# Log-distance MLP attention bias followed by per-position cross-head mixing

A Trainium2 kernel in raw Bass, and a series of changes to it. Each change is traced through the code, then its result is given.

The kernel walks eight regions of 128 query rows, with eight column blocks of 16 heads on the 128 partitions. GpSimd, helped by the vector engine in the later regions, builds normalised log distances, the scalar engine applies the hidden layer in a four-slot `hidden` ring, the tensor engine multiplies by `W2` into `bias`, and the vector engine adds bias and input into `y`. For the first four regions the columns from 512 on have distance zero, so the scalar engine adds a constant there. The tensor engine then mixes heads twice, once per column with the "b" matrices and once per row with the "a" matrices of the previous region, and the two results are summed in `mixed` and stored. Explicit semaphores with running counts order all engines and transfers, and row mixing of region k-1 is interleaved tile by tile with the bias of region k.

## The reference

~~~python
import numpy as np
import jax
import jax.numpy as jnp
def _softmax(x, axis=-1):
    return jax.nn.softmax(x, axis=axis)
def _gelu(x):
    return jax.nn.gelu(x, approximate=True)
def _silu(x):
    return jax.nn.silu(x)
def _sigmoid(x):
    return jax.nn.sigmoid(x)
def _layernorm(x, axis=-1, eps=1e-05):
    m = jnp.mean(x, axis=axis, keepdims=True)
    v = jnp.var(x, axis=axis, keepdims=True)
    return (x - m) / jnp.sqrt(v + eps)
def _scatter_add(tgt, idx, src, axis=0):
    return tgt.at[idx].add(src)
def _segment_sum(src, seg, n):
    return jax.ops.segment_sum(src, seg, n)
kernel_name = 'mk_conv_seq_d2_conv_nchw16_r2_356d16'
def setup_inputs(seed: int=0):
    np.random.seed(seed)
    _w = jnp.asarray
    def _rec_inputs():
        import jax
        import jax.numpy as jnp
        _gk = jax.random.key(seed)
        x = -7.109e-05 + 0.9999 * jax.random.normal(jax.random.fold_in(_gk, 1), (1, 16, 1024, 1024), jnp.float32)
        return x
    x = _rec_inputs()
    def _L0_conv_setup():
        import jax, jax.numpy as jnp
        import numpy as np
        EPS = 1e-06
        key = jax.random.key(seed)
        k0, k1, k2 = jax.random.split(key, 3)
        B, H, S, MW = (1, 16, 1024, 32)
        x = jax.random.normal(k0, (B, H, S, S), dtype=jnp.float32)
        W1 = jax.random.normal(k1, (1, MW), dtype=jnp.float32)
        b1 = jnp.zeros((MW,), dtype=jnp.float32)
        W2 = jax.random.normal(k2, (MW, H), dtype=jnp.float32) * (1.0 / np.sqrt(MW))
        b2 = jnp.zeros((H,), dtype=jnp.float32)
        c = jnp.float32(0.1)
        L_multiplier = jnp.float32(1.0)
        init_L = jnp.float32(512.0)
        return {'x': x, 'W1': W1, 'b1': b1, 'W2': W2, 'b2': b2, 'c': c, 'L_multiplier': L_multiplier, 'init_L': init_L}
    _L0_conv_all = _L0_conv_setup()
    _L0_conv_in = {k: v for k, v in _L0_conv_all.items() if k in ('W1', 'b1', 'W2', 'b2', 'c', 'L_multiplier', 'init_L')}
    del _L0_conv_all
    def _L1_conv_setup():
        import jax, jax.numpy as jnp
        import numpy as np
        B, N, T, S = (1, 16, 1024, 1024)
        G, I = (1, 2)
        M = N // G
        key = jax.random.key(seed)
        ks = jax.random.split(key, 8)
        return {'inputs': jax.random.normal(ks[0], (B, N, T, S), dtype=jnp.float32), 'qw1': jax.random.normal(ks[1], (B, T, G, I, M), dtype=jnp.float32) * 0.05, 'qw2': jax.random.normal(ks[2], (B, T, G, I, M), dtype=jnp.float32) * 0.05, 'kw1': jax.random.normal(ks[3], (B, S, G, I, M), dtype=jnp.float32) * 0.05, 'kw2': jax.random.normal(ks[4], (B, S, G, I, M), dtype=jnp.float32) * 0.05, 'qdd': jax.random.normal(ks[5], (B, T, G, M), dtype=jnp.float32) * 0.05, 'kdd': jax.random.normal(ks[6], (B, S, G, M), dtype=jnp.float32) * 0.05, 'w': jax.random.normal(ks[7], (G, M, M), dtype=jnp.float32) * 0.02}
    _L1_conv_all = _L1_conv_setup()
    _L1_conv_in = {k: v for k, v in _L1_conv_all.items() if k in ('qw1', 'qw2', 'kw1', 'kw2', 'qdd', 'kdd', 'w')}
    del _L1_conv_all
    return {'x': x, 'L0_conv_W1': _L0_conv_in['W1'], 'L0_conv_b1': _L0_conv_in['b1'], 'L0_conv_W2': _L0_conv_in['W2'], 'L0_conv_b2': _L0_conv_in['b2'], 'L0_conv_c': _L0_conv_in['c'], 'L0_conv_L_multiplier': _L0_conv_in['L_multiplier'], 'L0_conv_init_L': _L0_conv_in['init_L'], 'L1_conv_qw1': _L1_conv_in['qw1'], 'L1_conv_qw2': _L1_conv_in['qw2'], 'L1_conv_kw1': _L1_conv_in['kw1'], 'L1_conv_kw2': _L1_conv_in['kw2'], 'L1_conv_qdd': _L1_conv_in['qdd'], 'L1_conv_kdd': _L1_conv_in['kdd'], 'L1_conv_w': _L1_conv_in['w']}
def reference(x, L0_conv_W1, L0_conv_b1, L0_conv_W2, L0_conv_b2, L0_conv_c, L0_conv_L_multiplier, L0_conv_init_L, L1_conv_qw1, L1_conv_qw2, L1_conv_kw1, L1_conv_kw2, L1_conv_qdd, L1_conv_kdd, L1_conv_w):
    import jax
    import jax.numpy as jnp
    def _L0_conv_ref(x, W1, b1, W2, b2, c, L_multiplier, init_L):
        import jax, jax.numpy as jnp
        import numpy as np
        EPS = 1e-06
        S = x.shape[-1]
        idx = jnp.arange(S)
        rel = jnp.tril(idx[:, None] - idx[None, :]).astype(jnp.float32)
        threshold = jnp.abs(L_multiplier * init_L)
        pos = jnp.maximum(rel.max(axis=-1), threshold)[:, None]
        nd = jnp.log(jnp.abs(c * rel) + 1.0) / (jnp.log(jnp.abs(c * pos) + 1.0) + EPS)
        nd = nd.astype(x.dtype)
        h = jax.nn.relu(nd[..., None] * W1[0] + b1)
        bias = jnp.einsum('qkm,mh->qkh', h, W2) + b2
        return x + bias.transpose(2, 0, 1)[None]
    def _L1_conv_ref(inputs, qw1, qw2, kw1, kw2, qdd, kdd, w):
        import jax, jax.numpy as jnp
        import numpy as np
        B, N, T, S = (1, 16, 1024, 1024)
        G, I = (1, 2)
        M = N // G
        b, n, t, s = inputs.shape
        g, m = (w.shape[0], w.shape[1])
        x = inputs.reshape(b, g, m, t, s)
        wi = w + jnp.eye(m, dtype=w.dtype)
        ret = jnp.einsum('BGMTS,GMN->BGNTS', x, wi)
        hq = jnp.einsum('BGMTS,BTGIM->BGITS', x, qw1)
        ret = ret + jnp.einsum('BGITS,BTGIM->BGMTS', hq, qw2)
        hk = jnp.einsum('BGMTS,BSGIM->BGITS', x, kw1)
        ret = ret + jnp.einsum('BGITS,BSGIM->BGMTS', hk, kw2)
        ret = ret + jnp.einsum('BGMTS,BTGM->BGMTS', x, qdd)
        ret = ret + jnp.einsum('BGMTS,BSGM->BGMTS', x, kdd)
        return ret.reshape(b, n, t, s)
    def _gn(v, G=8, eps=1e-05):
        B_, C_, H_, W_ = v.shape
        g = v.reshape(B_, G, C_ // G, H_, W_)
        m = jnp.mean(g, axis=(2, 3, 4), keepdims=True)
        s = jnp.var(g, axis=(2, 3, 4), keepdims=True)
        return ((g - m) / jnp.sqrt(s + eps)).reshape(v.shape)
    def _ln_c(v, eps=1e-06):
        m = jnp.mean(v, axis=1, keepdims=True)
        s = jnp.var(v, axis=1, keepdims=True)
        return (v - m) / jnp.sqrt(s + eps)
    def _ln_t(v, eps=1e-05):
        m = jnp.mean(v, axis=-1, keepdims=True)
        s = jnp.var(v, axis=-1, keepdims=True)
        return (v - m) / jnp.sqrt(s + eps)
    def _to_tokens(v):
        B_, C_, H_, W_ = v.shape
        return v.reshape(B_, C_, H_ * W_).transpose(0, 2, 1)
    def _from_tokens(t, like):
        B_, C_, H_, W_ = like.shape
        return t.transpose(0, 2, 1).reshape(B_, C_, H_, W_)
    x = _L0_conv_ref(x, L0_conv_W1, L0_conv_b1, L0_conv_W2, L0_conv_b2, L0_conv_c, L0_conv_L_multiplier, L0_conv_init_L)
    x = _L1_conv_ref(x, L1_conv_qw1, L1_conv_qw2, L1_conv_kw1, L1_conv_kw2, L1_conv_qdd, L1_conv_kdd, L1_conv_w)
    return x
_drawn_inputs = setup_inputs
def setup_inputs(seed=0):
    import zlib
    import numpy as np
    out = dict(_drawn_inputs(seed))
    spreads = {'L0_conv_b1': (0.0, 0.1), 'L0_conv_b2': (0.0, 0.1)}
    factors = {'L1_conv_qw1': 4.033, 'L1_conv_qw2': 4.011, 'L1_conv_kw1': 3.98, 'L1_conv_kw2': 3.996}
    for name, (base, spread) in spreads.items():
        noise = np.random.default_rng([zlib.crc32(name.encode()), seed]).standard_normal(out[name].shape)
        drawn = base * np.exp(spread * noise) if base else spread * noise
        out[name] = jnp.asarray(drawn.astype(out[name].dtype))
    for name, factor in factors.items():
        out[name] = (out[name] * factor).astype(out[name].dtype)
    return out
~~~

## The kernel

This version passes the check below.

~~~python
import concourse.bass as bass
from concourse import mybir
F32 = mybir.dt.float32
ALU = mybir.AluOpType
ACT = mybir.ActivationFunctionType
P = 128
H = 16
S = 1024
BLOCKS = P // H
W = S // BLOCKS
REGIONS = S // W
HID = 32
SLOTS = P // HID
ROWS = 8
COLS = ROWS * W
BANK = 512
CHUNK = 32
CHUNKS = W // CHUNK
LAG = CHUNK // ROWS
CATCH_UP = (8, 10, 12, 15)
RING = 4
PAIRS = CHUNK // (2 * ROWS)
TILES = W // ROWS
HALF = REGIONS // 2
SETUP_TILES = 2
TABLE = S + W - 1
DMA = 16
PER_CHUNK = BLOCKS * DMA
EPS = 1e-6
def build(nc, x, W1, b1, W2, b2, c, L_mult, init_L, qw1, qw2, kw1, kw2, qdd, kdd, w, out):
    a_mats = nc.dram_tensor("a_mats", (REGIONS, CHUNKS, H, H * CHUNK), F32, kind="Internal").ap()
    b_mats = nc.dram_tensor("b_mats", (BLOCKS, CHUNKS, H, H * CHUNK), F32, kind="Internal").ap()
    from contextlib import ExitStack
    with ExitStack() as ctx:
        def sb(name, shape):
            return ctx.enter_context(nc.sbuf_tensor(name, shape, F32))
        def sem(name):
            return ctx.enter_context(nc.semaphore(name))
        y = sb("y", [P, W, W])
        mixed = sb("mixed", [P, W, W])
        mats = sb("mats", [P, 2, P, CHUNK])
        x_last = sb("x_last", [P, CHUNK, W])
        hidden = sb("hidden", [P, RING, COLS])
        log_table = sb("log_table", [P, TABLE])
        row_scale = sb("row_scale", [P, S])
        w2_blocks = sb("w2_blocks", [P, 2, P])
        ident = sb("ident", [P, P])
        w1_col = sb("w1_col", [P, 1])
        b1_col = sb("b1_col", [P, 1])
        b2_col = sb("b2_col", [P, 2])
        relu_b1 = sb("relu_b1", [P, 1])
        zero_col = sb("zero_col", [P, 1])
        slot_col = sb("slot_col", [P, 1])
        c_col = sb("c_col", [P, 1])
        thr_col = sb("thr_col", [P, 3])
        a_inputs = sb("a_inputs", [P, 896])
        spare_b = mixed[:].rearrange("p t s -> p (t s)")
        spare_a = x_last[:].rearrange("p t s -> p (t s)")
        comp = {"a": spare_a[:, 0:2048], "b": spare_b[:, 0:2048]}
        term = {"a": spare_a[:, 2048:4096], "b": spare_b[:, 2048:4096]}
        turned = {"a": term["a"], "b": spare_b[:, 4096:6144]}
        first = {"a": a_inputs[:, 0:256], "b": spare_b[:, 6144:6400]}
        second = {"a": a_inputs[:, 256:512], "b": spare_b[:, 6400:6656]}
        diag = {"a": a_inputs[:, 512:640], "b": spare_b[:, 6656:6784]}
        w_eye = a_inputs[:, 640:896]
        main = ctx.enter_context(nc.psum_tensor("main", [P, 2, COLS], F32))
        bias = ctx.enter_context(nc.psum_tensor("bias", [P, 2, COLS], F32))
        weights_in = {"a": sem("weights_in_a"), "b": sem("weights_in_b")}
        consts_in = sem("consts_in")
        w2_in = sem("w2_in")
        w1_in = sem("w1_in")
        b2_in = sem("b2_in")
        zeroed = sem("zeroed")
        mats_zeroed = sem("mats_zeroed")
        indices_made = sem("indices_made")
        ident_made = sem("ident_made")
        dve_step = sem("dve_step")
        logs_wanted = sem("logs_wanted")
        logs_made = sem("logs_made")
        tables_made = sem("tables_made")
        comp_made = sem("comp_made")
        a_transposed = sem("a_transposed")
        a_turned = sem("a_turned")
        b_mats_out = sem("b_mats_out")
        a_mats_out = sem("a_mats_out")
        relu_b1_made = sem("relu_b1_made")
        const_bias_made = sem("const_bias_made")
        const_bias_read = sem("const_bias_read")
        x_in = [sem(f"x_in{i}") for i in range(CHUNKS)]
        mats_in = [sem(f"mats_in{i}") for i in range(2)]
        nd_ready = sem("nd_ready")
        nd_dve_ready = sem("nd_dve_ready")
        hidden_ready = sem("hidden_ready")
        hidden_used = sem("hidden_used")
        y_ready = sem("y_ready")
        y_const_ready = sem("y_const_ready")
        main_ready = sem("main_ready")
        main_taken = sem("main_taken")
        out_done = sem("out_done")
        def region_tiles(k, T):
            return k * TILES + T
        def hidden_index(k, T, g, groups):
            if groups == 1:
                return k * TILES + T
            return (k - HALF) * (2 * TILES) + (HALF * TILES + g) + T * 2
        def hidden_slot(p, half, g, groups):
            return p * 2 + half if groups == 1 else 2 * half + g
        def nd_by_dve(T_half, g, groups):
            return groups == 2 and T_half == 1 and g == 1
        def nd_index(k, pair_of_tiles, T_half, g, groups):
            if groups == 1:
                return k * TILES + pair_of_tiles * 2 + T_half
            if nd_by_dve(T_half, g, groups):
                return (k - HALF) * (TILES // 2) + pair_of_tiles
            return (k - HALF) * (3 * TILES // 2) + pair_of_tiles * 3 + (HALF * TILES + 2 * T_half + g)
        def make_nd(eng, dst, t0, g):
            logs = log_table[:, bass.ds(t0 - SLOTS * W * g, ROWS)]
            scales = row_scale[:, bass.ds(t0, ROWS)]
            return eng.tensor_tensor(dst.rearrange("p (j s) -> p j s", j=ROWS),
                                     bass.AP(logs.tensor, logs.offset, [list(logs.ap[0]), [1, ROWS], [1, W]]),
                                     bass.AP(scales.tensor, scales.offset, [list(scales.ap[0]), [1, ROWS], [0, W]]),
                                     ALU.mult)
        def b_tile(k, T):
            return k * (2 * TILES) + (SETUP_TILES + T)
        def a_tile(k, T):
            return k * (2 * TILES) + (SETUP_TILES + TILES + T)
        def b_chunk(k, cc):
            return k * (2 * CHUNKS) + cc
        def a_chunk(k, cc):
            return k * (2 * CHUNKS) + (CHUNKS + cc)
        def tiles_before(chunk):
            return chunk * (2 * PAIRS) + SETUP_TILES
        def ring_use(chunk_of, k, cc):
            return k * CHUNKS + (chunk_of(0, cc) // 2 + 1)
        def wait(eng, semaphore, count):
            if not (isinstance(count, int) and count <= 0):
                eng.wait_ge(semaphore, count)
        def each_pair(eng, body, unrolled=False):
            if unrolled:
                for p in range(PAIRS):
                    body(p)
            else:
                with eng.Fori(0, PAIRS) as p:
                    body(p)
        def stages(eng, stage):
            stage(0, mix_a=False, groups=1)
            with eng.Fori(1, HALF) as k:
                stage(k, mix_a=True, groups=1)
            with eng.Fori(HALF, REGIONS) as k:
                stage(k, mix_a=True, groups=2)
            stage(REGIONS, mix_a=True, groups=0)
        def stage_steps(mix_a, groups):
            if not mix_a:
                return [(None, [T]) for T in range(TILES)]
            if not groups:
                return [(T, []) for T in range(TILES)]
            steps, done = [], 0
            for T in range(TILES):
                upto = T - LAG if T < TILES - len(CATCH_UP) else CATCH_UP[T - TILES + len(CATCH_UP)]
                steps.append((T, list(range(done, upto + 1))))
                done = max(done, upto + 1)
            steps += [(None, [T]) for T in range(done, TILES)]
            return steps
        low_half, high_half = slice(0, P // 2), slice(P // 2, P)
        def rows(tile, first_row, n):
            return tile[:, bass.ds(first_row, n), :].rearrange("p t s -> p (t s)")
        def slot_of(ring, slot):
            return ring[:, bass.ds(slot, 1), :].rearrange("p o c -> p (o c)")
        block = ctx.enter_context(nc.Block())
        @block.sync
        def _(sp):
            def load_compact(part, v1, v2, vd):
                for dst, src in ((first[part], v1), (second[part], v2)):
                    sp.dma_start(dst.rearrange("p (b i) -> p b i", b=BLOCKS),
                                 src.rearrange("o (b p) g i m -> p (o b) (g i m)", p=P)).then_inc(weights_in[part], DMA)
                sp.dma_start(diag[part].rearrange("p (b m) -> p b m", b=BLOCKS),
                             vd.rearrange("o (b p) g m -> p (o b) (g m)", p=P)).then_inc(weights_in[part], DMA)
            def load_biases():
                for q in range(SLOTS):
                    part = slice(HID * q, HID * (q + 1))
                    sp.dma_start(w1_col[part, :], W1.rearrange("o m -> m o")).then_inc(w1_in, DMA)
                    sp.dma_start(b1_col[part, :], b1.rearrange("(m o) -> m o", o=1)).then_inc(w1_in, DMA)
            sp.dma_start(c_col[:], c.partition_broadcast(P)).then_inc(consts_in, DMA)
            sp.dma_start(thr_col[:, 0:1], L_mult.partition_broadcast(P)).then_inc(consts_in, DMA)
            sp.dma_start(thr_col[:, 1:2], init_L.partition_broadcast(P)).then_inc(consts_in, DMA)
            load_compact("b", kw1, kw2, kdd)
            load_biases()
            def load_x(k, cc):
                into = x_last[:] if cc == CHUNKS - 1 else y[:, cc * CHUNK:(cc + 1) * CHUNK, :]
                for b in range(BLOCKS):
                    sp.dma_start(into[H * b:H * (b + 1)],
                                 x[0, :, bass.ds(k * W + cc * CHUNK, CHUNK), b * W:(b + 1) * W]).then_inc(x_in[cc], DMA)
            def store(k, cc):
                sp.wait_ge(main_taken, tiles_before(a_chunk(k, cc) + 1))
                for b in range(BLOCKS):
                    sp.dma_start(out[0, :, bass.ds(k * W + cc * CHUNK, CHUNK), b * W:(b + 1) * W],
                                 mixed[H * b:H * (b + 1), cc * CHUNK:(cc + 1) * CHUNK, :]).then_inc(out_done, DMA)
            def load_mats(chunk_of, k, cc):
                wait(sp, main_ready, tiles_before(chunk_of(k, cc) - 1))
                slot = cc % 2
                for b in range(BLOCKS):
                    dst = mats[H * b:H * (b + 1), slot, H * b:H * (b + 1), :].rearrange("p n e -> p (n e)")
                    if chunk_of is b_chunk:
                        src = b_mats[b, cc]
                    else:
                        src = a_mats[bass.ds(k, 1), cc].rearrange("o m f -> (o m) f")
                    sp.dma_start(dst, src).then_inc(mats_in[slot], DMA)
            def save_mats(part, mat, taken, done):
                for half in range(2):
                    sp.wait_ge(taken, half + 1)
                    src = turned[part][:, half * COLS:(half + 1) * COLS].rearrange("p (j e) -> p j e", e=CHUNK)
                    dst = mat[:, :, half * (H // 2):(half + 1) * (H // 2), :].rearrange(
                        "b j m (n e) -> (m n) (b j) e", e=CHUNK)
                    sp.dma_start(dst, src).then_inc(done, DMA)
            def stage(k, mix_a, groups):
                if mix_a:
                    if groups:
                        sp.wait_ge(main_ready, b_tile(k - 1, 0) + 1)
                        load_x(k, CHUNKS - 1)
                    load_mats(a_chunk, k - 1, 0)
                    load_mats(a_chunk, k - 1, 1)
                else:
                    load_x(k, 0)
                    sp.wait_ge(zeroed, 2)
                    for q in range(SLOTS):
                        sp.dma_start(bass.AP(w2_blocks, HID * q * 2 * P + H * q, [[2 * P, HID], [P + P // 2, 2], [1, H]]),
                                     bass.AP(W2.tensor, W2.offset, [[H, HID], [0, 2], [1, H]])).then_inc(w2_in, DMA)
                    load_compact("a", qw1, qw2, qdd)
                    sp.dma_start(w_eye, w.rearrange("g m n -> g (m n)").partition_broadcast(P))\
                        .then_inc(weights_in["a"], DMA)
                    for b in range(BLOCKS):
                        sp.dma_start(b2_col[H * b:H * (b + 1), 0:1], b2.rearrange("(h o) -> h o", o=1)).then_inc(b2_in, DMA)
                    for cc in range(1, CHUNKS):
                        load_x(k, cc)
                    save_mats("b", b_mats, main_taken, b_mats_out)
                    sp.wait_ge(b_mats_out, 2 * DMA)
                    sp.wait_ge(mats_zeroed, 2)
                for cc in range(CHUNKS):
                    if mix_a:
                        if groups and cc < CHUNKS - 1:
                            sp.wait_ge(main_ready, tiles_before(a_chunk(k - 1, cc) + 1))
                            load_x(k, cc)
                        if cc + 2 < CHUNKS:
                            load_mats(a_chunk, k - 1, cc + 2)
                        elif groups:
                            load_mats(b_chunk, k, cc + 2 - CHUNKS)
                        store(k - 1, cc)
                    elif cc < 2:
                        load_mats(b_chunk, k, cc)
                if groups:
                    load_mats(b_chunk, k, 2)
                    if not mix_a:
                        save_mats("a", a_mats, a_turned, a_mats_out)
                    load_mats(b_chunk, k, 3)
                if not mix_a:
                    sp.wait_ge(a_mats_out, 2 * DMA)
            stages(sp, stage)
            sp.wait_ge(out_done, REGIONS * CHUNKS * PER_CHUNK)
        @block.gpsimd
        def _(pool):
            nc.gpsimd.iota(log_table[:], pattern=[[1, TABLE]], base=-(W - 1), channel_multiplier=0,
                           allow_small_or_imprecise_dtypes=True).then_inc(indices_made, 1)
            pool.wait_ge(indices_made, 1)
            for q in range(SLOTS):
                nc.gpsimd.iota(slot_col[HID * q:HID * (q + 1), :], pattern=[[1, 1]], base=W * q,
                               channel_multiplier=0, allow_small_or_imprecise_dtypes=True).then_inc(indices_made, 1)
            pool.wait_ge(indices_made, SLOTS + 1)
            nc.gpsimd.memset(ident[:], 0.0).then_inc(ident_made, 1)
            pool.wait_ge(ident_made, 1)
            nc.gpsimd.affine_select(out=ident[:], in_=ident[:], compare_op=ALU.not_equal, fill=1.0, base=0,
                                    pattern=[[-1, P]], channel_multiplier=1).then_inc(ident_made, 1)
            pool.wait_ge(ident_made, 2)
            pool.wait_ge(tables_made, 1)
            pool.wait_ge(logs_made, 2)
            def stage(k, mix_a, groups):
                if not groups:
                    return
                for cc in range(CHUNKS):
                    def pair(p):
                        for half in range(2):
                            T = p * 2 + (2 * PAIRS * cc + half)
                            for g in range(groups):
                                if nd_by_dve(half, g, groups):
                                    continue
                                wait(pool, hidden_used, hidden_index(k, T, g, groups) - (RING - 1))
                                make_nd(pool, slot_of(hidden, hidden_slot(p, half, g, groups)), k * W + T * ROWS, g)\
                                    .then_inc(nd_ready, 1)
                    each_pair(pool, pair, unrolled=(not mix_a and cc == 0))
            stages(pool, stage)
        @block.scalar
        def _(act):
            def zero_mats(slot):
                part = mats[:, slot].rearrange("p n e -> p (n e)")
                nc.scalar.activation(part, zero_col[:].to_broadcast([P, P * CHUNK]), ACT.Copy).then_inc(mats_zeroed, 1)
            act.wait_ge(zeroed, 1)
            zero_mats(0)
            act.wait_ge(logs_wanted, 1)
            nc.scalar.activation(row_scale[:], row_scale[:], ACT.Ln, bias=1.0, scale=c_col[:, 0:1]).then_inc(logs_made, 1)
            act.wait_ge(logs_wanted, 2)
            nc.scalar.activation(log_table[:], log_table[:], ACT.Ln, bias=1.0, scale=c_col[:, 0:1]).then_inc(logs_made, 1)
            act.wait_ge(w1_in, 2 * SLOTS * DMA)
            nc.scalar.activation(relu_b1[:], b1_col[:], ACT.Relu).then_inc(relu_b1_made, 1)
            zero_mats(1)
            def stage(k, mix_a, groups):
                if not groups:
                    return
                for cc in range(CHUNKS):
                    def pair(p):
                        for half in range(2):
                            T = p * 2 + (2 * PAIRS * cc + half)
                            for g in range(groups):
                                made = nd_index(k, p + PAIRS * cc, half, g, groups)
                                act.wait_ge(nd_dve_ready if nd_by_dve(half, g, groups) else nd_ready, made + 1)
                                tile = slot_of(hidden, hidden_slot(p, half, g, groups))
                                nc.scalar.activation(tile, tile, ACT.Relu, bias=b1_col[:, 0:1],
                                                     scale=w1_col[:, 0:1]).then_inc(hidden_ready, 1)
                    each_pair(act, pair, unrolled=(not mix_a and cc == 0))
                    if not mix_a and cc == 0:
                        for half in range(2):
                            act.wait_ge(main_ready, half + 1)
                            nc.scalar.activation(turned["b"][:, half * COLS:(half + 1) * COLS], slot_of(main, half),
                                                 ACT.Copy).then_inc(main_taken, 1)
                        act.wait_ge(const_bias_read, 1)
                    if groups == 1:
                        act.wait_ge(x_in[cc], k * PER_CHUNK + PER_CHUNK)
                        if mix_a:
                            act.wait_ge(main_ready, tiles_before(a_chunk(k - 1, cc) + 1))
                        chunk = y[high_half, cc * CHUNK:(cc + 1) * CHUNK, :]
                        x_chunk = x_last[high_half] if cc == CHUNKS - 1 else chunk
                        nc.scalar.activation(chunk, x_chunk, ACT.Identity, bias=b2_col[high_half, 1:2])\
                            .then_inc(y_const_ready, 1)
                if mix_a:
                    act.wait_ge(out_done, k * (CHUNKS * PER_CHUNK))
                else:
                    act.wait_ge(b_mats_out, 2 * DMA)
                with act.Fori(0, TILES // 2) as p:
                    for half in range(2):
                        T = p * 2 + half
                        act.wait_ge(main_ready, b_tile(k, T) + 1)
                        nc.scalar.activation(mixed[:, :, bass.ds(T * ROWS, ROWS)],
                                             slot_of(main, half).rearrange("p (s t) -> p t s", s=ROWS),
                                             ACT.Copy).then_inc(main_taken, 1)
            stages(act, stage)
        @block.vector
        def _(dve):
            steps = [0]
            def step(instruction):
                steps[0] += 1
                instruction.then_inc(dve_step, 1)
                dve.wait_ge(dve_step, steps[0])
            def absolute(ap):
                return dve.scalar_tensor_tensor(out=ap, in0=ap, scalar=-1.0, in1=ap, op0=ALU.mult, op1=ALU.max)
            dve.memset(zero_col[:], 0.0).then_inc(zeroed, 1)
            dve.memset(w2_blocks[:], 0.0).then_inc(zeroed, 1)
            dve.wait_ge(consts_in, 3 * DMA)
            step(absolute(c_col[:]))
            step(dve.tensor_tensor(thr_col[:, 2:3], thr_col[:, 0:1], thr_col[:, 1:2], ALU.mult))
            step(absolute(thr_col[:, 2:3]))
            dve.wait_ge(indices_made, SLOTS + 1)
            step(dve.tensor_scalar(row_scale[:], log_table[:, W - 1:], thr_col[:, 2:3], None, ALU.max))
            dve.sem_inc(logs_wanted, 1)
            dve.tensor_scalar(log_table[:], log_table[:], slot_col[:, 0:1], 0.0, ALU.subtract, ALU.max)\
               .then_inc(logs_wanted, 1)
            def square(ap):
                return ap.rearrange("p (b m n) -> p b m n", b=BLOCKS, m=H)
            def rank_one(part, i, dst):
                shape = [P, BLOCKS, H, H]
                u = first[part].rearrange("p (b i m) -> p b i m", b=BLOCKS, i=2)[:, :, i, :]
                v = second[part].rearrange("p (b i m) -> p b i m", b=BLOCKS, i=2)[:, :, i, :]
                return dve.tensor_tensor(square(dst), u.unsqueeze(3).to_broadcast(shape),
                                         v.unsqueeze(2).to_broadcast(shape), ALU.mult)
            def diagonal(ap, blocks):
                return bass.AP(ap.tensor, ap.offset, [list(ap.ap[0]), [H * H, blocks], [H + 1, H]])
            def compact(part):
                dve.wait_ge(weights_in[part], DMA * (3 + (part == "a")))
                if part == "a":
                    eye = diagonal(w_eye, 1)
                    step(dve.tensor_scalar(eye, eye, 1.0, None, ALU.add))
                rank_one(part, 0, comp[part])
                step(rank_one(part, 1, term[part]))
                step(dve.tensor_tensor(comp[part], comp[part], term[part], ALU.add))
                if part == "a":
                    whole = comp[part].rearrange("p (b f) -> p b f", b=BLOCKS)
                    step(dve.tensor_tensor(whole, whole, w_eye.unsqueeze(1).to_broadcast([P, BLOCKS, H * H]), ALU.add))
                on = diagonal(comp[part], BLOCKS)
                dve.tensor_tensor(on, on, diag[part].rearrange("p (b m) -> p b m", b=BLOCKS), ALU.add)\
                   .then_inc(comp_made, 1)
            dve.wait_ge(logs_made, 1)
            step(dve.tensor_scalar(row_scale[:], row_scale[:], EPS, None, ALU.add))
            dve.reciprocal(row_scale[:], row_scale[:]).then_inc(tables_made, 1)
            compact("b")
            dve.wait_ge(b2_in, BLOCKS * DMA)
            step(dve.tensor_copy(b2_col[:, 1:2], b2_col[:, 0:1]))
            dve.wait_ge(const_bias_made, 1)
            dve.tensor_tensor(b2_col[P // 2:, 1:2], b2_col[P // 2:, 0:1], bias[P // 2:, 1, 0:1], ALU.add)\
               .then_inc(const_bias_read, 1)
            dve.wait_ge(const_bias_read, 1)
            def finish_tile(k, T, half):
                dve.wait_ge(main_taken, b_tile(k, TILES - 1) + 1)
                dve.wait_ge(main_ready, a_tile(k, T) + 1)
                dve.tensor_tensor(rows(mixed, T * ROWS, ROWS), slot_of(main, half), rows(mixed, T * ROWS, ROWS),
                                  ALU.add).then_inc(main_taken, 1)
            def falling(half, first_col, first_partition, partitions, n_rows):
                return bass.AP(bias, first_partition * 2 * COLS + half * COLS + first_col + W - 1,
                               [[2 * COLS, partitions], [W, n_rows], [-1, W]])
            def add_bias(k, cc, T, half, groups):
                dve.wait_ge(x_in[cc], k * PER_CHUNK + PER_CHUNK)
                dve.wait_ge(hidden_used, hidden_index(k, T, groups - 1, groups) + 1)
                x_of, first = (x_last, T * ROWS - cc * CHUNK) if cc == CHUNKS - 1 else (y, T * ROWS)
                if groups == 2:
                    dve.scalar_tensor_tensor(out=y[:, T * ROWS:(T + 1) * ROWS, :], in0=falling(half, 0, 0, P, ROWS),
                                             scalar=b2_col[:, 0:1], in1=x_of[:, first:first + ROWS, :],
                                             op0=ALU.add, op1=ALU.add).then_inc(y_ready, 1)
                    return
                for n in range(2):
                    top = n * (ROWS // 2)
                    add = dve.scalar_tensor_tensor(
                        out=y[low_half, T * ROWS + top:T * ROWS + top + ROWS // 2, :],
                        in0=falling(half, n * BANK, n * (P // 2), P // 2, ROWS // 2), scalar=b2_col[low_half, 0:1],
                        in1=x_of[low_half, first + top:first + top + ROWS // 2, :], op0=ALU.add, op1=ALU.add)
                add.then_inc(y_ready, 1)
            def stage(k, mix_a, groups):
                for a, biases in stage_steps(mix_a, groups):
                    for T in biases:
                        if groups == 2 and T % 2 == 0:
                            n = hidden_index(k, T + 1, 1, groups)
                            dve.wait_ge(hidden_used, n - (RING - 1))
                            make_nd(dve, hidden[:, 3, :], k * W + (T + 1) * ROWS, 1).then_inc(nd_dve_ready, 1)
                    if a is not None:
                        finish_tile(k - 1, a, a % 2)
                    for T in biases:
                        add_bias(k, T // (2 * PAIRS), T, T % 2, groups)
                if not mix_a:
                    dve.wait_ge(y_const_ready, CHUNKS)
                    compact("a")
                    for half in range(2):
                        dve.wait_ge(a_transposed, half + 1)
                        dve.tensor_copy(turned["a"][:, half * COLS:(half + 1) * COLS], slot_of(bias, half))\
                           .then_inc(a_turned, 1)
            stages(dve, stage)
        @block.tensor
        def _(pe):
            def transposes(part, psum, ready):
                pe.wait_ge(comp_made, 1 + (part == "a"))
                for half in range(2):
                    for b in range(BLOCKS):
                        at = (2 * b + half) * P
                        mm = pe.transpose(psum[:, half, b * P:(b + 1) * P], comp[part][:, at:at + P], ident[:])
                    mm.then_inc(ready, 1)
            pe.wait_ge(ident_made, 2)
            transposes("b", main, main_ready)
            pe.wait_ge(w2_in, SLOTS * DMA)
            pe.wait_ge(relu_b1_made, 1)
            for g in range(2):
                mm = pe.matmul(bias[:, 1, 0:1], w2_blocks[:, g, :], relu_b1[:, 0:1], start=(g == 0), stop=(g == 1))
            mm.then_inc(const_bias_made, 1)
            pe.wait_ge(const_bias_read, 1)
            def a_rows(k, cc, T, half, first_row):
                pe.wait_ge(main_taken, a_tile(k, T) - 1)
                for j in range(ROWS):
                    mm = pe.matmul(main[:, half, j * W:(j + 1) * W],
                                   mats[:, cc % 2, :, first_row + j], y[:, T * ROWS + j, :], start=True, stop=True)
                mm.then_inc(main_ready, 1)
            def bias_tile(k, T, groups):
                half, p = T % 2, T % (2 * PAIRS) // 2
                wait(pe, y_ready, region_tiles(k, T) - 1)
                pe.wait_ge(hidden_ready, hidden_index(k, T, groups - 1, groups) + 1)
                for at in range(0, COLS, BANK):
                    for g in range(groups):
                        into = low_half if (g if groups == 2 else at // BANK) == 0 else high_half
                        mm = pe.matmul(bias[into, half, at:at + BANK], w2_blocks[:, g, P // 2 * g:P // 2 * (g + 1)],
                                       hidden[:, hidden_slot(p, half, g, groups), at:at + BANK],
                                       start=True, stop=True)
                        if at == COLS - BANK:
                            mm.then_inc(hidden_used, 1)
            def stage(k, mix_a, groups):
                for a, biases in stage_steps(mix_a, groups):
                    if a is not None:
                        cc = a // (2 * PAIRS)
                        if a % (2 * PAIRS) == 0:
                            pe.wait_ge(mats_in[cc % 2], ring_use(a_chunk, k - 1, cc) * PER_CHUNK)
                        a_rows(k - 1, cc, a, a % 2, a * ROWS - cc * CHUNK)
                    for T in biases:
                        bias_tile(k, T, groups)
                if not groups:
                    return
                pe.wait_ge(y_ready, region_tiles(k, TILES))
                if groups == 1:
                    pe.wait_ge(y_const_ready, k * CHUNKS + CHUNKS)
                for cc in range(CHUNKS):
                    pe.wait_ge(mats_in[cc % 2], ring_use(b_chunk, k, cc) * PER_CHUNK)
                    def columns(p):
                        for half in range(2):
                            T = p * 2 + (2 * PAIRS * cc + half)
                            pe.wait_ge(main_taken, b_tile(k, T) - 1)
                            for j in range(ROWS):
                                at = p * (2 * ROWS) + (half * ROWS + j)
                                mm = pe.matmul(main[:, half, j * W:(j + 1) * W], mats[:, cc % 2, :, at],
                                               y[:, :, cc * CHUNK + at],
                                               start=True, stop=True)
                            mm.then_inc(main_ready, 1)
                    each_pair(pe, columns, unrolled=True)
                    if not mix_a and cc == 1:
                        transposes("a", bias, a_transposed)
            stages(pe, stage)
_INS = ["x", "L0_conv_W1", "L0_conv_b1", "L0_conv_W2", "L0_conv_b2", "L0_conv_c", "L0_conv_L_multiplier",
        "L0_conv_init_L", "L1_conv_qw1", "L1_conv_qw2", "L1_conv_kw1", "L1_conv_kw2", "L1_conv_qdd", "L1_conv_kdd",
        "L1_conv_w"]
def kernel(**inputs):
    import numpy as np
    import concourse.bacc as bacc
    from concourse.bass_utils import run_bass_kernel_spmd
    nc = bacc.Bacc("TRN2", target_bir_lowering=False, num_devices=1)
    arrays, args = {}, []
    for name in _INS:
        a = np.ascontiguousarray(inputs[name])
        if a.ndim < 2 and a.size == 1:
            a = a.reshape(1, 1)
        arrays[f"in_{name}"] = a
        args.append(nc.dram_tensor(f"in_{name}", a.shape, mybir.dt.from_np(a.dtype), kind="ExternalInput").ap())
    result = nc.dram_tensor("out_mixed", (1, H, S, S), F32, kind="ExternalOutput").ap()
    build(nc, *args, result)
    r = run_bass_kernel_spmd(nc, [arrays], core_ids=[0])
    return r.results[0]["out_mixed"]
~~~

## The check

Each version is built for the chip and then run in the instruction-level simulator with its race detector on. The run must end, and the outputs must be finite and agree with the reference within bounds. A version can fail by a data race (a PSUM bank conflict among them), a semaphore race, a deadlock, NaN or inf, wrong values, a read of memory that it has not written, or a refusal by the build. The simulator fills memory that was never written with NaN and refuses most reads of bytes that still belong to an earlier tile.

## Change 1, to the kernel above

~~~diff
--- before.py
+++ after.py
@@ -17,7 +17,7 @@
 CHUNK = 32
 CHUNKS = W // CHUNK
 LAG = CHUNK // ROWS
-CATCH_UP = (8, 10, 12, 15)
+CATCH_UP = (8, 9, 10, 11)
 RING = 4
 PAIRS = CHUNK // (2 * ROWS)
 TILES = W // ROWS
@@ -215,7 +215,8 @@
             def stage(k, mix_a, groups):
                 if mix_a:
                     if groups:
-                        sp.wait_ge(main_ready, b_tile(k - 1, 0) + 1)
+                        sp.wait_ge(y_const_ready, k * CHUNKS if groups == 1 else HALF * CHUNKS)
+                        sp.wait_ge(y_ready, region_tiles(k, 0))
                         load_x(k, CHUNKS - 1)
                     load_mats(a_chunk, k - 1, 0)
                     load_mats(a_chunk, k - 1, 1)
~~~

The change lowers the last entries of `CATCH_UP` and makes the sync engine's `x_last` load wait on `y_const_ready` and `y_ready` instead of `main_ready`. Two things are to be checked: whether the new counts cover every scalar and vector read of `x_last` before it is refilled, and whether each `bias_tile` and `add_bias` under the new `stage_steps` waits only on work issued ahead of it.

In each one-group stage the scalar engine increments `y_const_ready` four times, and the fourth instruction reads `x_last[high_half]`. Through stage k-1 that makes 4k for k = 1 to 3, and 16 = `HALF * CHUNKS` from k = 4 on, because two-group stages issue no such read. Vector reads sit in `add_bias` for tiles 12 to 15, and `region_tiles(k, 0)` = 16k counts all of them. Only the second add of a one-group tile increments, but the Trainium skill's page "PSUM — Partial Sum Buffer" gives VectorE a strict FIFO. The "a" weights kept in `x_last` are drained by `sp.wait_ge(a_mats_out, 2 * DMA)`.

With (8, 9, 10, 11), steps 4 to 15 carry `[T - 4]` and tiles 12 to 15 follow alone. Tensor step T needs `finish_tile` T-2 and add T-6, both in vector step T-2, which needs no tensor step after T-2. A `make_nd` in vector step T needs tile T-5 used, from tensor step T-1. The scalar engine's chunk c+1 needs row chunk c mixed, and tile 4c+4 comes in step 4c+8. Every wait points at earlier work.

Verdict: it passes the check.

Result: the version passed the check.

## Change 2, on top of change 1

~~~diff
--- before.py
+++ after.py
@@ -17,7 +17,7 @@
 CHUNK = 32
 CHUNKS = W // CHUNK
 LAG = CHUNK // ROWS
-CATCH_UP = (8, 9, 10, 11)
+CATCH_UP = (8, 10, 12, 15)
 RING = 4
 PAIRS = CHUNK // (2 * ROWS)
 TILES = W // ROWS
@@ -432,7 +432,6 @@
                     for T in biases:
                         add_bias(k, T // (2 * PAIRS), T, T % 2, groups)
                 if not mix_a:
-                    dve.wait_ge(y_const_ready, CHUNKS)
                     compact("a")
                     for half in range(2):
                         dve.wait_ge(a_transposed, half + 1)
~~~

The change restores the former `CATCH_UP` entries and removes the vector engine's wait on `y_const_ready` ahead of `compact("a")`. Two things are to be checked: whether the restored schedule writes each row of `y` only after `a_rows` has read it, and whether the scalar engine's reads of `x_last[high_half]` are ordered before `compact("a")` writes `comp["a"]` and `term["a"]`.

Steps 13, 14 and 15 now carry [9, 10], [11, 12] and [13, 14, 15]. In each, the vector engine issues `finish_tile` for row tile a before `add_bias`, and that waits for `main_ready` of `a_tile(k - 1, a) + 1`. The eighth matmul of `a_rows` raises it, and the Trainium skill's page "TensorE: Matmul & The Clock Gate" has matmuls complete in program order. No bias tile exceeds its step's a, so rows of `y` are written only after they were read.

In chunk 3 of stage 0 the scalar engine issues four Relu instructions and then the Identity that reads `x_last[high_half]` and raises `y_const_ready` to 4. The vector engine's last `add_bias` waits for `hidden_used` 16, which reaches back through `hidden_ready` 16 to the sixteenth Relu and no further.

`compact("a")` then waits only for `weights_in["a"]` and its own steps. `rank_one(part, 0, comp[part])` writes `spare_a[:, 0:2048]`, rows 0 to 15 of `x_last` on all 128 partitions, while the Identity may still read partitions 64 to 127. The tensor engine's wait on `y_const_ready` holds matmuls, not this write, so the two race.

Verdict: it fails with a data race.

Result: the version failed with a data race.

~~~text
RaceCondition: Single-core race (core 0)
WRITE(x_last) without proper synchronization with prior op READ(x_last) which is Activation instruction #27, but this WRITE is only synchronized with Activation instructions through #26.
Prior Instruction I-2100 : ACT Activation wait:S[x_in3]>=128 out=[dt.float32@y_set+1060864:[[16384, 64], [1, 4096]]] in=[dt.float32@x_last_set+262144:[[4096, 64], [1, 4096]], dt.float32@b2_col_set+129:[[2, 64], [1, 1]], 1, 0] func=ActivationFunctionType.Identity  update:S[y_const_ready]++1
Current Instruction I-2677 : DVE TensorTensor wait:S[dve_step]>=9 out=[dt.float32@x_last_set:[[4096, 128], [1, 2048]]] in=[dt.float32@a_inputs_set:[[896, 128], [32, 8], [1, 16], [0, 16]], dt.float32@a_inputs_set+256:[[896, 128], [32, 8], [0, 16], [1, 16]]] op=AluOpType.mult 
~~~

## Change 3, to the kernel above

~~~diff
--- before.py
+++ after.py
@@ -16,8 +16,7 @@
 BANK = 512
 CHUNK = 32
 CHUNKS = W // CHUNK
-LAG = CHUNK // ROWS
-CATCH_UP = (8, 10, 12, 15)
+BIAS_UPTO = {1: (-1,-1,-1,-1,0,1,2,3,4,5,6,7,8,9,10,11), 2: (-1,-1,-1,-1,0,1,2,3,4,5,6,7,8,9,10,11)}
 RING = 4
 PAIRS = CHUNK // (2 * ROWS)
 TILES = W // ROWS
@@ -156,7 +155,7 @@
                 return [(T, []) for T in range(TILES)]
             steps, done = [], 0
             for T in range(TILES):
-                upto = T - LAG if T < TILES - len(CATCH_UP) else CATCH_UP[T - TILES + len(CATCH_UP)]
+                upto = BIAS_UPTO[groups][T]
                 steps.append((T, list(range(done, upto + 1))))
                 done = max(done, upto + 1)
             steps += [(None, [T]) for T in range(done, TILES)]
@@ -183,7 +182,6 @@
             sp.dma_start(c_col[:], c.partition_broadcast(P)).then_inc(consts_in, DMA)
             sp.dma_start(thr_col[:, 0:1], L_mult.partition_broadcast(P)).then_inc(consts_in, DMA)
             sp.dma_start(thr_col[:, 1:2], init_L.partition_broadcast(P)).then_inc(consts_in, DMA)
-            load_compact("b", kw1, kw2, kdd)
             load_biases()
             def load_x(k, cc):
                 into = x_last[:] if cc == CHUNKS - 1 else y[:, cc * CHUNK:(cc + 1) * CHUNK, :]
@@ -225,11 +223,12 @@
                     for q in range(SLOTS):
                         sp.dma_start(bass.AP(w2_blocks, HID * q * 2 * P + H * q, [[2 * P, HID], [P + P // 2, 2], [1, H]]),
                                      bass.AP(W2.tensor, W2.offset, [[H, HID], [0, 2], [1, H]])).then_inc(w2_in, DMA)
+                    for b in range(BLOCKS):
+                        sp.dma_start(b2_col[H * b:H * (b + 1), 0:1], b2.rearrange("(h o) -> h o", o=1)).then_inc(b2_in, DMA)
+                    load_compact("b", kw1, kw2, kdd)
                     load_compact("a", qw1, qw2, qdd)
                     sp.dma_start(w_eye, w.rearrange("g m n -> g (m n)").partition_broadcast(P))\
                         .then_inc(weights_in["a"], DMA)
-                    for b in range(BLOCKS):
-                        sp.dma_start(b2_col[H * b:H * (b + 1), 0:1], b2.rearrange("(h o) -> h o", o=1)).then_inc(b2_in, DMA)
                     for cc in range(1, CHUNKS):
                         load_x(k, cc)
                     save_mats("b", b_mats, main_taken, b_mats_out)
@@ -315,11 +314,12 @@
                                 nc.scalar.activation(tile, tile, ACT.Relu, bias=b1_col[:, 0:1],
                                                      scale=w1_col[:, 0:1]).then_inc(hidden_ready, 1)
                     each_pair(act, pair, unrolled=(not mix_a and cc == 0))
-                    if not mix_a and cc == 0:
+                    if not mix_a and cc == CHUNKS - 2:
                         for half in range(2):
                             act.wait_ge(main_ready, half + 1)
                             nc.scalar.activation(turned["b"][:, half * COLS:(half + 1) * COLS], slot_of(main, half),
                                                  ACT.Copy).then_inc(main_taken, 1)
+                    if not mix_a and cc == 0:
                         act.wait_ge(const_bias_read, 1)
                     if groups == 1:
                         act.wait_ge(x_in[cc], k * PER_CHUNK + PER_CHUNK)
@@ -388,7 +388,6 @@
             dve.wait_ge(logs_made, 1)
             step(dve.tensor_scalar(row_scale[:], row_scale[:], EPS, None, ALU.add))
             dve.reciprocal(row_scale[:], row_scale[:]).then_inc(tables_made, 1)
-            compact("b")
             dve.wait_ge(b2_in, BLOCKS * DMA)
             step(dve.tensor_copy(b2_col[:, 1:2], b2_col[:, 0:1]))
             dve.wait_ge(const_bias_made, 1)
@@ -420,7 +419,8 @@
                         in1=x_of[low_half, first + top:first + top + ROWS // 2, :], op0=ALU.add, op1=ALU.add)
                 add.then_inc(y_ready, 1)
             def stage(k, mix_a, groups):
-                for a, biases in stage_steps(mix_a, groups):
+                to_add = []
+                for a, biases in stage_steps(mix_a, groups) + [(None, [])]:
                     for T in biases:
                         if groups == 2 and T % 2 == 0:
                             n = hidden_index(k, T + 1, 1, groups)
@@ -428,8 +428,11 @@
                             make_nd(dve, hidden[:, 3, :], k * W + (T + 1) * ROWS, 1).then_inc(nd_dve_ready, 1)
                     if a is not None:
                         finish_tile(k - 1, a, a % 2)
-                    for T in biases:
+                    for T in to_add:
                         add_bias(k, T // (2 * PAIRS), T, T % 2, groups)
+                    to_add = biases
+                    if not mix_a and TILES // 2 in biases:
+                        compact("b")
                 if not mix_a:
                     dve.wait_ge(y_const_ready, CHUNKS)
                     compact("a")
@@ -448,7 +451,6 @@
                         mm = pe.transpose(psum[:, half, b * P:(b + 1) * P], comp[part][:, at:at + P], ident[:])
                     mm.then_inc(ready, 1)
             pe.wait_ge(ident_made, 2)
-            transposes("b", main, main_ready)
             pe.wait_ge(w2_in, SLOTS * DMA)
             pe.wait_ge(relu_b1_made, 1)
             for g in range(2):
@@ -481,6 +483,8 @@
                             pe.wait_ge(mats_in[cc % 2], ring_use(a_chunk, k - 1, cc) * PER_CHUNK)
                         a_rows(k - 1, cc, a, a % 2, a * ROWS - cc * CHUNK)
                     for T in biases:
+                        if not mix_a and T == 3 * TILES // 4:
+                            transposes("b", main, main_ready)
                         bias_tile(k, T, groups)
                 if not groups:
                     return
~~~

The change takes bias steps from `BIAS_UPTO`, defers each `add_bias` by one step, and moves the `"b"` weight loads, `compact("b")`, its transposes and the `turned["b"]` copies into or later within the first stage. Two things are to be checked: whether the relocated `"b"` chain can complete without its engines waiting on one another in a cycle, and whether each `bias` half is read before `bias_tile` rewrites it.

The sync engine issues the "b" loads after its wait on `zeroed`, which two opening memsets satisfy. In stage 0 the vector engine runs `compact("b")` after step 8, which has issued add 7; beyond add 7 it waits only for `weights_in["b"]` at 48 and its own steps. The tensor engine transposes just before tile 12, so tiles 0 to 11 must be issued first. They need twelve Relu results, and the scalar engine waits for `main_ready` only after chunk 2, whose Relu instructions end at tile 11. Tile 11 also needs adds 0 to 9, and add 9 is issued in vector step 10, after `compact("b")`. `save_mats` is reached with all x loads issued. No circle closes.

`bias_tile` waits for `y_ready` at 16k + T - 1, so from T = 2 on add T-2, the last reader of that half, is complete. In stage 0 it is issued in vector step T-1. With mixing, tile T-4 in tensor step T needs add T-6, issued in vector step T-1 after `finish_tile` T-1, which needs `a_rows` T-1 and the column copies of the previous stage. That step's `make_nd` needs tile T-6 used, from tensor step T-2. The added `(None, [])` step issues add 15, completing the count.

Verdict: it passes the check.

Result: the version passed the check.

## Change 4, on top of change 3

~~~diff
--- before.py
+++ after.py
@@ -16,7 +16,7 @@
 BANK = 512
 CHUNK = 32
 CHUNKS = W // CHUNK
-BIAS_UPTO = {1: (-1,-1,-1,-1,0,1,2,3,4,5,6,7,8,9,10,11), 2: (-1,-1,-1,-1,0,1,2,3,4,5,6,7,8,9,10,11)}
+BIAS_LAG = {1: 5, 2: 4}
 RING = 4
 PAIRS = CHUNK // (2 * ROWS)
 TILES = W // ROWS
@@ -153,13 +153,9 @@
                 return [(None, [T]) for T in range(TILES)]
             if not groups:
                 return [(T, []) for T in range(TILES)]
-            steps, done = [], 0
-            for T in range(TILES):
-                upto = BIAS_UPTO[groups][T]
-                steps.append((T, list(range(done, upto + 1))))
-                done = max(done, upto + 1)
-            steps += [(None, [T]) for T in range(done, TILES)]
-            return steps
+            lag = BIAS_LAG[groups]
+            return ([(T, [T - lag] if T >= lag else []) for T in range(TILES)]
+                    + [(None, [T]) for T in range(TILES - lag, TILES)])
         low_half, high_half = slice(0, P // 2), slice(P // 2, P)
         def rows(tile, first_row, n):
             return tile[:, bass.ds(first_row, n), :].rearrange("p t s -> p (t s)")
@@ -275,6 +271,8 @@
                 if not groups:
                     return
                 for cc in range(CHUNKS):
+                    if mix_a and cc == 0:
+                        pool.wait_ge(tables_made, 2)
                     def pair(p):
                         for half in range(2):
                             T = p * 2 + (2 * PAIRS * cc + half)
@@ -314,11 +312,6 @@
                                 nc.scalar.activation(tile, tile, ACT.Relu, bias=b1_col[:, 0:1],
                                                      scale=w1_col[:, 0:1]).then_inc(hidden_ready, 1)
                     each_pair(act, pair, unrolled=(not mix_a and cc == 0))
-                    if not mix_a and cc == CHUNKS - 2:
-                        for half in range(2):
-                            act.wait_ge(main_ready, half + 1)
-                            nc.scalar.activation(turned["b"][:, half * COLS:(half + 1) * COLS], slot_of(main, half),
-                                                 ACT.Copy).then_inc(main_taken, 1)
                     if not mix_a and cc == 0:
                         act.wait_ge(const_bias_read, 1)
                     if groups == 1:
@@ -329,6 +322,11 @@
                         x_chunk = x_last[high_half] if cc == CHUNKS - 1 else chunk
                         nc.scalar.activation(chunk, x_chunk, ACT.Identity, bias=b2_col[high_half, 1:2])\
                             .then_inc(y_const_ready, 1)
+                    if not mix_a and cc == 1:
+                        for half in range(2):
+                            act.wait_ge(main_ready, half + 1)
+                            nc.scalar.activation(turned["b"][:, half * COLS:(half + 1) * COLS], slot_of(main, half),
+                                                 ACT.Copy).then_inc(main_taken, 1)
                 if mix_a:
                     act.wait_ge(out_done, k * (CHUNKS * PER_CHUNK))
                 else:
@@ -387,7 +385,8 @@
                    .then_inc(comp_made, 1)
             dve.wait_ge(logs_made, 1)
             step(dve.tensor_scalar(row_scale[:], row_scale[:], EPS, None, ALU.add))
-            dve.reciprocal(row_scale[:], row_scale[:]).then_inc(tables_made, 1)
+            for part in (slice(0, W), slice(W, S)):
+                dve.reciprocal(row_scale[:, part], row_scale[:, part]).then_inc(tables_made, 1)
             dve.wait_ge(b2_in, BLOCKS * DMA)
             step(dve.tensor_copy(b2_col[:, 1:2], b2_col[:, 0:1]))
             dve.wait_ge(const_bias_made, 1)
@@ -431,7 +430,7 @@
                     for T in to_add:
                         add_bias(k, T // (2 * PAIRS), T, T % 2, groups)
                     to_add = biases
-                    if not mix_a and TILES // 2 in biases:
+                    if not mix_a and TILES // 4 in biases:
                         compact("b")
                 if not mix_a:
                     dve.wait_ge(y_const_ready, CHUNKS)
@@ -483,7 +482,7 @@
                             pe.wait_ge(mats_in[cc % 2], ring_use(a_chunk, k - 1, cc) * PER_CHUNK)
                         a_rows(k - 1, cc, a, a % 2, a * ROWS - cc * CHUNK)
                     for T in biases:
-                        if not mix_a and T == 3 * TILES // 4:
+                        if not mix_a and T == TILES // 2:
                             transposes("b", main, main_ready)
                         bias_tile(k, T, groups)
                 if not groups:
~~~

The change replaces `BIAS_UPTO` with a lag per group count, splits the `row_scale` reciprocal in two, and runs the `"b"` preparation earlier in the first stage. Two things are to be checked: whether every `make_nd` reads only `row_scale` columns whose reciprocal is finished, and whether the scalar engine's wait for the `"b"` transposes comes after all the `hidden` tiles that the tensor engine needs to reach them.

In stage 0, `make_nd` takes eight columns of `row_scale` from T * 8, so tiles 0 to 15 read columns 0 to 127. That is the first reciprocal, `slice(0, W)`, and GpSimd has waited for `tables_made` at 1. Later stages read columns from 128 on, and `pool.wait_ge(tables_made, 2)` stands ahead of each stage's first tile. The vector engine's own `make_nd` starts at k = 4, where it waits for `hidden_used` of 64; that count comes through scalar and tensor work on GpSimd tiles made after `tables_made` reached 2.

The scalar engine waits for the "b" transposes after chunk 1, with Relu tiles 0 to 7 already issued. The tensor engine transposes before tile 8, so it needs exactly those eight `hidden` tiles and, for tile 7, adds 0 to 5. Add 5 is in vector step 6. `compact("b")` follows step 4 and itself waits only for its own steps and for landed weights, whose loads the sync engine issues after `zeroed`. The Identity of chunk 1 needs `x_in[1]`, issued before `save_mats`.

In mixed one-group steps, tile T-5 needs add T-7, from vector step T-1. Each wait has its source ahead of it.

Verdict: it passes the check.

Result: the version passed the check.

## Change 5, on top of change 4

~~~diff
--- before.py
+++ after.py
@@ -178,6 +178,7 @@
             sp.dma_start(c_col[:], c.partition_broadcast(P)).then_inc(consts_in, DMA)
             sp.dma_start(thr_col[:, 0:1], L_mult.partition_broadcast(P)).then_inc(consts_in, DMA)
             sp.dma_start(thr_col[:, 1:2], init_L.partition_broadcast(P)).then_inc(consts_in, DMA)
+            load_compact("b", kw1, kw2, kdd)
             load_biases()
             def load_x(k, cc):
                 into = x_last[:] if cc == CHUNKS - 1 else y[:, cc * CHUNK:(cc + 1) * CHUNK, :]
@@ -209,7 +210,7 @@
             def stage(k, mix_a, groups):
                 if mix_a:
                     if groups:
-                        sp.wait_ge(main_ready, b_tile(k - 1, 0) + 1)
+                        sp.wait_ge(y_ready, region_tiles(k, 0))
                         load_x(k, CHUNKS - 1)
                     load_mats(a_chunk, k - 1, 0)
                     load_mats(a_chunk, k - 1, 1)
~~~

The change adds a `load_compact("b", kw1, kw2, kdd)` call ahead of `load_biases()` and gates the `x_last` load on `y_ready` instead of `main_ready`. Two things are to be checked: whether every transfer into `first["b"]`, `second["b"]` and `diag["b"]` has landed when the `weights_in` wait releases `compact("b")`, and whether all reads of `x_last` are ordered before its reload.

The added call sends `kw1` to `first["b"]`, `kw2` to `second["b"]` and `kdd` to `diag["b"]`, all inside `mixed`. The call already in stage 0, after the `b2_col` loads, sends the same three again. Between them the sync engine waits only on `zeroed`, raised by two vector memsets; it never waits on `weights_in["b"]`. The Trainium skill's page "DMA: Bandwidth & Descriptors" says that two transfers through the same engine and queue are not ordered in their writes, and that only the completion semaphore orders them. The second write of `first["b"]` therefore races with the first. Both carry the same values, so on a chip this overlap alone would leave the same bytes.

A second fault is the count: six transfers post 96, while `compact("b")` is released at 48, which increments of both sets can fill. The overlapping write is met first, because the vector engine must still pass `b2_in`, the constant bias and four adds.

The `x_last` reload holds: `y_ready` at 16k covers vector reads, and the sync engine's earlier `main_ready` wait for column tiles covers the scalar reads through the tensor engine's `y_const_ready` wait.

Verdict: it fails with a data race.

Result: the version failed with a data race.

~~~text
RaceCondition: Single-core race (core 0)
WRITE(mixed) without proper synchronization with prior op WRITE(mixed) that updates weights_in_b to 16, but this WRITE only waited on weights_in_b >= 0. Both are SDMA packets (numbered per (queue, engine) ring, over the whole run, in the order their producers registered them): prior is packets on HWDGE queue of SP (qSPDynamicHW) engines 0,1,2,3,4,5,6,7,8,9,10,11,12,13,14,15 (#3 on engine 0); current is packets on HWDGE queue of SP (qSPDynamicHW) engines 0,1,2,3,4,5,6,7,8,9,10,11,12,13,14,15 (#34 on engine 0): same ring (engine 0), but no packet from #3 up to (not including) #34 carries DMB or  [cut]
[cut]
~~~

## Change 6, to the kernel above

~~~diff
--- before.py
+++ after.py
@@ -467,8 +467,8 @@
                 pe.wait_ge(hidden_ready, hidden_index(k, T, groups - 1, groups) + 1)
                 for at in range(0, COLS, BANK):
                     for g in range(groups):
-                        into = low_half if (g if groups == 2 else at // BANK) == 0 else high_half
-                        mm = pe.matmul(bias[into, half, at:at + BANK], w2_blocks[:, g, P // 2 * g:P // 2 * (g + 1)],
+                        part = slice(0, P) if groups == 1 else slice(P // 2 * g, P // 2 * (g + 1))
+                        mm = pe.matmul(bias[part, half, at:at + BANK], w2_blocks[:, g, part],
                                        hidden[:, hidden_slot(p, half, g, groups), at:at + BANK],
                                        start=True, stop=True)
                         if at == COLS - BANK:
~~~

The change makes each one-group matmul in `bias_tile` use all columns of `w2_blocks[:, 0]` and write all partitions of `bias`, in both banks. Two things are to be checked: whether the `bias` partitions and bank that `add_bias` reads through `falling` for each `n` hold the values for `y[low_half]`, and whether the wider writes stay ordered after earlier reads of the same `bias` half.

`w2_blocks` is cleared by `dve.memset(w2_blocks[:], 0.0)`, and the `W2` transfers then fill two places per slot q: columns 16q to 16q+15 of group 0, and columns 64+16q to 64+16q+15 of group 1. Columns 64 to 127 of `w2_blocks[:, 0]` stay zero. With `part = slice(0, P)`, every one-group matmul therefore puts the bias on partitions 0 to 63 and zeros on partitions 64 to 127, in both banks.

`add_bias` still calls `falling(half, n * BANK, n * (P // 2), P // 2, ROWS // 2)`. For n = 0 it reads partitions 0 to 63 of the first bank, which are right. For n = 1 it reads partitions 64 to 127 of the second bank, which are zero; the values for rows 4 to 7 lie on partitions 0 to 63 of that bank, unread. In regions 0 to 3, rows 4 to 7 of every tile of `y[low_half]` become x plus `b2` without the hidden-layer term.

The order holds: `y_ready` at 16k + T - 1 means add T-2 has read this half, and `const_bias_read` precedes all tiles. The mixing then carries the error into the output for those rows and columns below 512.

Verdict: it gives wrong values.

Result: the version gave wrong values.

~~~text
output 0 (1, 16, 1024, 1024): relative error 1.171e-01 (under 2e-2 is asked for); farthest at (0, 15, 494, 12): -0.19146960973739624 for -2.8111560344696045
~~~

## Change 7, on top of change 3

~~~diff
--- before.py
+++ after.py
@@ -182,6 +182,7 @@
             sp.dma_start(c_col[:], c.partition_broadcast(P)).then_inc(consts_in, DMA)
             sp.dma_start(thr_col[:, 0:1], L_mult.partition_broadcast(P)).then_inc(consts_in, DMA)
             sp.dma_start(thr_col[:, 1:2], init_L.partition_broadcast(P)).then_inc(consts_in, DMA)
+            load_compact("b", kw1, kw2, kdd)
             load_biases()
             def load_x(k, cc):
                 into = x_last[:] if cc == CHUNKS - 1 else y[:, cc * CHUNK:(cc + 1) * CHUNK, :]
@@ -223,12 +224,11 @@
                     for q in range(SLOTS):
                         sp.dma_start(bass.AP(w2_blocks, HID * q * 2 * P + H * q, [[2 * P, HID], [P + P // 2, 2], [1, H]]),
                                      bass.AP(W2.tensor, W2.offset, [[H, HID], [0, 2], [1, H]])).then_inc(w2_in, DMA)
-                    for b in range(BLOCKS):
-                        sp.dma_start(b2_col[H * b:H * (b + 1), 0:1], b2.rearrange("(h o) -> h o", o=1)).then_inc(b2_in, DMA)
-                    load_compact("b", kw1, kw2, kdd)
                     load_compact("a", qw1, qw2, qdd)
                     sp.dma_start(w_eye, w.rearrange("g m n -> g (m n)").partition_broadcast(P))\
                         .then_inc(weights_in["a"], DMA)
+                    for b in range(BLOCKS):
+                        sp.dma_start(b2_col[H * b:H * (b + 1), 0:1], b2.rearrange("(h o) -> h o", o=1)).then_inc(b2_in, DMA)
                     for cc in range(1, CHUNKS):
                         load_x(k, cc)
                     save_mats("b", b_mats, main_taken, b_mats_out)
@@ -314,12 +314,11 @@
                                 nc.scalar.activation(tile, tile, ACT.Relu, bias=b1_col[:, 0:1],
                                                      scale=w1_col[:, 0:1]).then_inc(hidden_ready, 1)
                     each_pair(act, pair, unrolled=(not mix_a and cc == 0))
-                    if not mix_a and cc == CHUNKS - 2:
+                    if not mix_a and cc == 0:
                         for half in range(2):
                             act.wait_ge(main_ready, half + 1)
                             nc.scalar.activation(turned["b"][:, half * COLS:(half + 1) * COLS], slot_of(main, half),
                                                  ACT.Copy).then_inc(main_taken, 1)
-                    if not mix_a and cc == 0:
                         act.wait_ge(const_bias_read, 1)
                     if groups == 1:
                         act.wait_ge(x_in[cc], k * PER_CHUNK + PER_CHUNK)
@@ -388,6 +387,7 @@
             dve.wait_ge(logs_made, 1)
             step(dve.tensor_scalar(row_scale[:], row_scale[:], EPS, None, ALU.add))
             dve.reciprocal(row_scale[:], row_scale[:]).then_inc(tables_made, 1)
+            compact("b")
             dve.wait_ge(b2_in, BLOCKS * DMA)
             step(dve.tensor_copy(b2_col[:, 1:2], b2_col[:, 0:1]))
             dve.wait_ge(const_bias_made, 1)
@@ -431,8 +431,6 @@
                     for T in to_add:
                         add_bias(k, T // (2 * PAIRS), T, T % 2, groups)
                     to_add = biases
-                    if not mix_a and TILES // 2 in biases:
-                        compact("b")
                 if not mix_a:
                     dve.wait_ge(y_const_ready, CHUNKS)
                     compact("a")
@@ -451,6 +449,7 @@
                         mm = pe.transpose(psum[:, half, b * P:(b + 1) * P], comp[part][:, at:at + P], ident[:])
                     mm.then_inc(ready, 1)
             pe.wait_ge(ident_made, 2)
+            transposes("b", main, main_ready)
             pe.wait_ge(w2_in, SLOTS * DMA)
             pe.wait_ge(relu_b1_made, 1)
             for g in range(2):
@@ -483,8 +482,6 @@
                             pe.wait_ge(mats_in[cc % 2], ring_use(a_chunk, k - 1, cc) * PER_CHUNK)
                         a_rows(k - 1, cc, a, a % 2, a * ROWS - cc * CHUNK)
                     for T in biases:
-                        if not mix_a and T == 3 * TILES // 4:
-                            transposes("b", main, main_ready)
                         bias_tile(k, T, groups)
                 if not groups:
                     return
~~~

The change moves the `"b"` weight loads, `compact("b")`, its transposes and the `turned["b"]` copies back to setup and the first chunk, keeping `BIAS_UPTO` and the deferred `add_bias`. Two things are to be checked: whether one `"b"` load, computation, transpose and copy remains on each engine in an order that can complete, and whether the deferred adds satisfy the `y_ready` waits in `bias_tile`.

`load_compact("b", kw1, kw2, kdd)` is added ahead of `load_biases()` and deleted from stage 0, so three transfers bring `weights_in["b"]` to the awaited 48. `compact("b")` is likewise issued once, after the reciprocal that raises `tables_made`. `transposes("b", main, main_ready)` is the tensor engine's first work and needs only `ident_made` and `comp_made`. The scalar engine's copies follow Relu tiles 0 to 3, which GpSimd feeds with no `hidden_used` wait. The constant bias then needs `w2_in`, `relu_b1_made` and `b2_in`; the Relu of `b1_col` precedes those copies, and the transfers depend only on `zeroed`. The chain runs from loads to `const_bias_read` in one direction.

In stage 0, vector step T issues add T-1, and `bias_tile` T asks for add T-2, issued a step earlier. With mixing, tile T-4 in tensor step T asks for add T-6, issued in vector step T-1 behind `finish_tile` T-1; that needs `a_rows` T-1 and tile T-6, both already issued. A `make_nd` there needs tile T-6 used. Tile 12 asks for add 10, from vector step 15. The final `(None, [])` issues add 15, completing 16 per stage.

Verdict: it passes the check.

Result: the version passed the check.
